# A change to a kernel

A Trainium2 kernel in Tile. Each change is traced through the code before it is run; then its result is given, and at the end why.

## The inputs

The reference program's inputs, by name, type and shape:

~~~text
x: float32 [3327, 256]
adj: float32 [3327, 3327]
L0_gnn_W1: float32 [64, 256]
L0_gnn_W2: float32 [64, 64]
L0_gnn_W3: float32 [64, 256]
L0_gnn_U1: float32 [2, 256, 256]
L0_gnn_U2: float32 [2, 256, 256]
L0_gnn_ln_g: float32 [256]
L0_gnn_ln_b: float32 [256]
L1_gnn_W_proj: float32 [256, 256]
L1_gnn_b_proj: float32 [256]
L1_gnn_W_gcn: float32 [256, 256]
L1_gnn_b_gcn: float32 [256]
L2_gnn_W: float32 [256, 256]
L2_gnn_a: float32 [512]
L3_gnn_W: float32 [256, 256]
L3_gnn_a: float32 [512, 1]
~~~

## The kernel

This version passes the check below. Parts that the changes do not touch are left out, as marked.

~~~python
import math
from contextlib import ExitStack
import concourse.bass as bass
import concourse.tile as tile
from concourse import bass_isa, mybir
from concourse.masks import make_identity
from concourse._compat import with_exitstack
F32 = mybir.dt.float32
BF16 = mybir.dt.bfloat16
I32 = mybir.dt.int32
U8 = mybir.dt.uint8
I8 = mybir.dt.int8
AF = mybir.ActivationFunctionType
ALU = mybir.AluOpType
AX = mybir.AxisListType
PSUM = bass.MemoryType.PSUM
DRAM = bass.MemoryType.DRAM
P = 128
N = 3327
NT = 26
NP = NT * P
LAST = N - (NT - 1) * P
D = 256
DA = 64
XW = D + 2
HB = NT // 2
QB = [range(0, 7), range(7, 14), range(14, 20), range(20, 26)]
SUB = 1664
ROUNDS = 5
ON_ACT = [2, 1, 1, 2, 1]
JB = 4
FG = 3
ALPHA = 4.5
ALPHA_LAST = 5.5
ONE = 2.0**23
LOG = ONE / math.log(2)
HALF_CHUNKS = [(0, 512), (512, 512), (1024, 512), (1536, 128)]
LAST_ROWS = [(0, LAST - LAST % 16), (LAST - LAST % 16, LAST)]
EPS = 1e-5
TOP_P = 0.9
TOP_K = 700
NEG = -9000000000000000.0
SLOPE = 0.2
GROUP = 3
CHUNKS = [(c, min(512, NP - c)) for c in range(0, NP, 512)]
QUADS = [list(range(j, min(j + 4, NT))) for j in range(0, NT, 4)]
def rows_of(it):
    return P if it < NT - 1 else LAST
# ... lines 49 to 72 left out
):
    nc = tc.nc
    const = ctx.enter_context(tc.tile_pool(name="const", bufs=1))
    small = ctx.enter_context(tc.tile_pool(name="small", bufs=4))
    ps_bufs = {}
    dram = ctx.enter_context(tc.tile_pool(name="dram", bufs=1, space=DRAM))
    ident = const.tile([P, P], F32, name="ident")
    make_identity(nc, ident)
    def ps_big():
        return ps_bufs["pool"].tile([P, 512], F32, tag="big", bufs=ps_bufs["big"], name="ps_big")
    def ps_small():
        return ps_bufs["pool"].tile([P, 512], F32, tag="small", bufs=ps_bufs["small"], name="ps_small")
    def ps_out():
        return ps_bufs["pool"].tile([P, D], F32, tag="out", bufs=2, name="ps_out")
    def bcast_row(ap, n, name, pool):
        t = pool.tile([P, n], F32, name=name)
        nc.sync.dma_start(t, bass.AP(tensor=ap.tensor, offset=ap.offset, ap=[[0, P], [1, n]]))
        return t
    def load_kxn(ap, name, pool):
        t = pool.tile([P, 2, D], F32, name=name)
        nc.sync.dma_start(t, ap.rearrange("(c p) n -> p c n", p=P))
        return t
    def row_t(src, pool, tag, bufs):
        ps = ps_small()
        for c in range(2):
            nc.tensor.transpose(ps[:, c * P : (c + 1) * P], src[:, c * P : (c + 1) * P], ident)
        t = pool.tile([P, 2, P], F32, tag=tag, bufs=bufs, name=tag)
        nc.scalar.copy(t.rearrange("p c r -> p (c r)"), ps[:, :D])
        return t
    def stats_of(dst, src):
        st = small.tile([P, 6], F32, name="bn_st")
        nc.vector.bn_stats(st, src)
        nc.vector.bn_aggr(dst, st)
    def rstd_all(mv, pool, name):
        r = pool.tile([P, NT], F32, name=name)
        nc.vector.tensor_scalar(r, mv[:, :, 1], EPS, None, ALU.add)
        nc.scalar.activation(r, r, AF.Sqrt)
        nc.vector.reciprocal(r, r)
        return r
    def normed(dst, src, mv, rstd, it, relu):
        nc.vector.tensor_scalar(dst, src, mv[:, it, 0:1], rstd[:, it : it + 1], ALU.subtract, ALU.mult)
        if relu:
            nc.vector.tensor_scalar(dst, dst, 0.0, None, ALU.max)
    def weighted_rows(w, wt_pool, rhs, ps, engines):
        for n, quad in enumerate(QUADS):
# ... lines 118 to 120 left out
            wt = wt_pool.tile([P, 512], F32, tag="wt", bufs=3, name="wt")
# ... lines 122 to 130 left out
    def keep_ties(val, t, mthr_of, eq, cs, accum=None):
        nc.vector.tensor_scalar(eq, val, t, None, ALU.is_equal)
        mthr = mthr_of(val)
        nc.vector.tensor_tensor_scan(cs, eq, eq, 0.0, ALU.add, ALU.max)
        nc.vector.scalar_tensor_tensor(eq, cs, mthr, eq, ALU.is_lt, ALU.mult)
        nc.vector.scalar_tensor_tensor(val, eq, t, val, ALU.mult, ALU.add, accum_out=accum)
    zz_d = dram.tile([NP, D], F32, name="zz_d")
    xf_d = dram.tile([NP, D], F32, name="xf_d")
    xf2_d = dram.tile([NP, D], F32, name="xf2_d")
    def layer0_general(l0):
        wp = l0.enter_context(tc.tile_pool(name="l0w", bufs=1))
        xp = l0.enter_context(tc.tile_pool(name="l0x", bufs=2))
        pp = l0.enter_context(tc.tile_pool(name="l0p", bufs=4))
        ap_ = l0.enter_context(tc.tile_pool(name="l0adj", bufs=3))
        jp = l0.enter_context(tc.tile_pool(name="l0junk", bufs=1))
        tp = l0.enter_context(tc.tile_pool(name="l0t", bufs=2))
        sp = l0.enter_context(tc.tile_pool(name="l0s", bufs=2))
        w1s = wp.tile([P, 2, DA], F32, name="w1s")
        nc.sync.dma_start(w1s, w1t.rearrange("(c p) n -> p c n", p=P))
        w2s = wp.tile([DA, 2 * DA], F32, name="w2s")
        w3s = wp.tile([P, 2, 2 * DA], F32, name="w3s")
# ... lines 152 to 154 left out
        u1s = wp.tile([P, 2, 2, D], F32, name="u1s")
        u2s = wp.tile([P, 2, 2, D], F32, name="u2s")
# ... lines 157 to 159 left out
        rr = wp.tile([P, NT], F32, name="rr")
        kt = wp.tile([P, NP], F32, name="kt")
        def x_tile(name):
            return xp.tile([P, NT, XW], F32, tag="x", name=name)
        h = x_tile("h0")
# ... lines 165 to 168 left out
        mv = wp.tile([P, NT, 2], F32, name="mv0")
        for it in range(NT):
            stats_of(mv[:, it, :], h[:, it, :D])
        rstd = rstd_all(mv, wp, "rstd0")
        def keys_of(xt, s, it):
            ps = ps_small()
            for c in range(2):
                nc.tensor.matmul(ps[:, :P], w3s[:, c, :], xt[:, c, :], start=(c == 0), stop=(c == 1))
            b = s * DA
            nc.scalar.copy(kt[b : b + DA, it * P : (it + 1) * P], ps[b : b + DA, :P])
        for it in range(NT):
# ... lines 180 to 182 left out
        def neighbours(s, it, xf):
            acc = ps_bufs["pool"].tile([P, XW], F32, tag="acc", name="acc")
            w = XW if s == 0 else D
            for hb in range(2):
                blk = ap_.tile([P, HB, P], F32, tag="blk", name="blk")
# ... lines 188 to 197 left out
            row = tp.tile([P, D], F32, tag="xf_row", name="xf_row")
# ... lines 199 to 202 left out
        def probabilities(s, it, xa):
# ... lines 204 to 207 left out
            t1 = tp.tile([DA, P], F32, tag="t1", name="t1")
# ... lines 209 to 211 left out
            q = tp.tile([P, P], F32, tag="q", name="q")
            nc.scalar.copy(q, ps[:, :P])
            p = pp.tile([P, NP], F32, tag="p", name="p")
# ... lines 215 to 221 left out
            nmax = small.tile([P, 1], F32, name="nmax")
            nc.vector.tensor_reduce(nmax, p[:, :N], AX.X, ALU.max, negate=True)
            z = small.tile([P, 1], F32, name="z")
# ... lines 225 to 229 left out
        def nucleus(ps_, on_act, between):
            g = len(ps_)
            t = sp.tile([P, GROUP], F32, tag="t", name="t")
            cand = sp.tile([P, GROUP], F32, tag="cand", name="cand")
            ncand = sp.tile([P, GROUP], F32, tag="ncand", name="ncand")
            f = sp.tile([P, GROUP], F32, tag="f", name="f")
            pm = sp.tile([P, GROUP], F32, tag="pm", name="pm")
            base = sp.tile([P, GROUP], F32, tag="base", name="base")
            ga = sp.tile([P, GROUP], F32, tag="ga", name="ga")
            sa = sp.tile([P, GROUP], F32, tag="sa", name="sa")
            nc.vector.memset(t, 2.0**-16)
            def mass(i):
                junk = jp.tile([P, NP], BF16, tag="junk_v", name="junk_v")
                nc.vector.scalar_tensor_tensor(
                    junk, ps_[i], cand[:, i : i + 1], ps_[i], ALU.is_ge, ALU.mult, accum_out=f[:, i : i + 1]
                )
            def mass_act(i):
                c = slice(i, i + 1)
                for func, acc in ((AF.Relu, ga), (AF.Sign, sa)):
                    junk = jp.tile([P, NP], BF16, tag="junk_a", name="junk_a")
                    nc.scalar.activation(junk, ps_[i], func, bias=ncand[:, c], accum_out=acc[:, c])
            def mass_act_end(i):
                c = slice(i, i + 1)
                nc.vector.tensor_scalar(sa[:, c], sa[:, c], float(NP), 0.5, ALU.add, ALU.mult)
                nc.vector.scalar_tensor_tensor(f[:, c], sa[:, c], cand[:, c], ga[:, c], ALU.mult, ALU.add)
            def take(c):
                nc.vector.scalar_tensor_tensor(
                    pm[:, c], f[:, c], TOP_P, cand[:, c], ALU.is_ge, ALU.mult
                )
                nc.vector.tensor_tensor(t[:, c], t[:, c], pm[:, c], ALU.max)
# ... lines 260 to 289 left out
        def keep_nucleus(p, t):
            def ties(val):
                sgt = small.tile([P, 1], F32, name="sgt")
                nc.vector.scalar_tensor_tensor(val, val, t, val, ALU.is_gt, ALU.mult, accum_out=sgt)
                rt = small.tile([P, 1], F32, name="rt")
                nc.vector.reciprocal(rt, t)
                nc.vector.tensor_scalar(sgt, sgt, -1.0, TOP_P, ALU.mult, ALU.add)
                nc.vector.tensor_scalar(sgt, sgt, rt, 1.0, ALU.mult, ALU.add)
                return sgt
            total = small.tile([P, 1], F32, name="total")
            eq = jp.tile([P, NP], BF16, tag="eq", name="eq")
            cs = jp.tile([P, NP], F32, tag="cs", name="cs")
# ... lines 302 to 305 left out
        xa, xf = h, h
        groups = [list(range(i, min(i + GROUP, NT))) for i in range(0, NT, GROUP)]
        for s in range(2):
            xa_next = x_tile("xa1") if s == 0 else None
# ... lines 310 to 312 left out
            for tiles in groups:
                ps_ = [probabilities(s, it, xa) for it in tiles]
                xft = {}
                def between(r):
                    if r % 9 == 4 and r // 9 < len(tiles):
                        it = tiles[r // 9]
                        xft[it] = neighbours(s, it, xf)
                on_act = [len(tiles) - 1] if len(tiles) > 1 else []
                t = nucleus(ps_, on_act, between)
                for i, it in enumerate(tiles):
                    if s == 0:
                        base = h[:, it, :D]
                    else:
                        base = tp.tile([P, D], F32, tag="base", name="base_row")
# ... lines 327 to 332 left out
                    else:
                        row = tp.tile([P, D], F32, tag="xa_row", name="xa_row")
# ... lines 335 to 343 left out
                    zrow = tp.tile([P, D], F32, tag="zrow", name="zrow")
# ... lines 345 to 349 left out
    def layers123_general(g):
        psum = g.enter_context(tc.tile_pool(name="psum_g", bufs=1, space=PSUM))
        ps_bufs.update(pool=psum, big=2, small=2)
        res = g.enter_context(tc.tile_pool(name="res", bufs=1))
        work = g.enter_context(tc.tile_pool(name="work", bufs=2))
        def ps_acc(k):
            return psum.tile([P, D + 1], F32, tag=f"acc{k % 4}", name=f"ps_acc{k % 4}")
        def resident(tag):
            return res.tile([P, NT, D], F32, tag=tag, name=tag)
        wps = load_kxn(w_proj, "wps", res)
        wgs = load_kxn(w_gcn, "wgs", res)
        g_b = bcast_row(ln_g, D, "g_b", res)
        b_b = bcast_row(ln_b, D, "b_b", res)
        bp = res.tile([P, 2], F32, name="bp")
        nc.sync.dma_start(bp, b_proj.rearrange("(c p) -> p c", p=P))
        bg = bcast_row(b_gcn, D, "bg", res)
        def weights_of(w, a, name):
            t = res.tile([P, 2, D + 2], F32, name=name)
            nc.sync.dma_start(t[:, :, :D], w.rearrange("(c p) n -> p c n", p=P))
            ab = work.tile([P, 2 * D], F32, tag="ab", bufs=1, name="ab")
            nc.sync.dma_start(ab, bass.AP(tensor=a.tensor, offset=a.offset, ap=[[0, P], [1, 2 * D]]))
            for c in range(2):
                for k in range(2):
                    junk = work.tile([P, D], F32, tag="junk_w", bufs=1, name="junk_w")
# ... lines 374 to 380 left out
        def rstd_of(mv, name, n):
            r = work.tile([P, 4], F32, tag=name, name=name)
            nc.vector.tensor_scalar(r[:, :n], mv[:, :n, 1], EPS, None, ALU.add)
            nc.scalar.activation(r[:, :n], r[:, :n], AF.Sqrt)
            nc.vector.reciprocal(r[:, :n], r[:, :n])
            return r
        def normed_t(src, mv, rstd, k):
            hr = work.tile([P, D], F32, tag="hr", name="hr")
            nc.vector.tensor_scalar(hr, src, mv[:, k, 0:1], rstd[:, k : k + 1], ALU.subtract, ALU.mult)
            ps = ps_small()
            for c in range(2):
                nc.tensor.transpose(ps[:, c * P : (c + 1) * P], hr[:, c * P : (c + 1) * P], ident)
            t = work.tile([P, 2, P], F32, tag="ht", name="ht")
            nc.scalar.activation(t.rearrange("p c r -> p (c r)"), ps[:, :D], AF.Relu)
            return t
        def stats_tile(name):
            return work.tile([P, 4, 2], F32, tag=name, name=name)
        xs = resident("xs")
        hz = resident("hz")
        nc.gpsimd.memset(xs[:, NT - 1, :], 0.0)
        gw = res.tile([P, NT, D + 1], F32, tag="rhs", bufs=1, name="gw")
# ... lines 402 to 410 left out
        for span in spans:
# ... lines 412 to 424 left out
            for k, it in enumerate(span):
# ... lines 426 to 433 left out
                h2 = work.tile([P, 2, P], F32, tag="h2", name="h2")
# ... lines 435 to 441 left out
        def feat_into(it, po):
            pre = work.tile([P, D], F32, tag="pre", name="pre")
            nc.vector.tensor_tensor(pre, po, bg, ALU.add)
            nc.vector.scalar_tensor_tensor(xn[:, it, :], pre, 0.0, xs[:, it, :], ALU.max, ALU.add)
        def load_adj_rows(pool, it, **kw):
            t = pool.tile([P, NP], F32, tag="adj", name="adj_rows", **kw)
            r = rows_of(it)
            if r < P:
                nc.vector.memset(t, 0.0)
            for r0, r1 in LAST_ROWS if r < P else [(0, P)]:
                nc.sync.dma_start(t[r0:r1, :N], adj[it * P + r0 : it * P + r1, :])
            return t
        with tc.tile_pool(name="l1g", bufs=2) as lg, tc.tile_pool(name="l1g1", bufs=1) as lg1:
            for it in range(NT):
                ar = load_adj_rows(lg, it)
                fl = lg1.tile([P, NP], F32, tag="fl", name="fl")
# ... lines 458 to 463 left out
                t = small.tile([P, 1], F32, name="tk_t")
                cand = small.tile([P, 1], F32, name="tk_cand")
                cnt = small.tile([P, 1], F32, name="tk_cnt")
                base = small.tile([P, 1], F32, name="tk_base")
                junk = lg1.tile([P, NP], BF16, tag="junk", name="junk")
# ... lines 469 to 481 left out
                def ties(val):
                    above = small.tile([P, 1], F32, name="above")
                    nc.vector.tensor_scalar(junk, val, t, None, ALU.is_gt, ALU.add, accum_out=above)
                    nc.vector.scalar_tensor_tensor(val, val, t, val, ALU.is_gt, ALU.mult)
                    nc.vector.tensor_scalar(above, above, -1.0, TOP_K + 1.0, ALU.mult, ALU.add)
                    return above
                eq = lg1.tile([P, NP], BF16, tag="eq", name="eq")
                cs = lg1.tile([P, NP], F32, tag="cs", name="cs")
# ... lines 490 to 493 left out
        def attention(xin, w, eye, finish):
            wh = res.tile([P, NT, D + 1], F32, tag="rhs", bufs=1, name="wh")
            nc.gpsimd.memset(wh[:, :, D:], 1.0)
            sd = res.tile([P, NT, 2], F32, tag="sd", name="sd")
# ... lines 498 to 511 left out
            with tc.tile_pool(name="att", bufs=2) as at, tc.tile_pool(name="att1", bufs=1) as at1:
                dk = at1.tile([P, NP], F32, name="dk")
# ... lines 514 to 520 left out
                low = at1.tile([P, 1], F32, name="low")
# ... lines 522 to 524 left out
                d2 = at1.tile([P, NT], F32, name="d2")
                nc.vector.tensor_scalar(d2, sd[:, :, 1], SLOPE, None, ALU.mult)
                if not eye:
                    part = at1.tile([P, D], F32, name="part")
# ... lines 529 to 532 left out
                    ones = at1.tile([P, P], F32, name="ones")
# ... lines 534 to 536 left out
                    whsum = at1.tile([P, D], F32, name="whsum")
                    nc.scalar.copy(whsum, ps[:, :D])
                def rows_ahead(span):
                    n = len(span)
                    top = at.tile([P, 4], F32, tag="top", name="top")
                    for k, it in enumerate(span):
                        pos = at.tile([P, NP], U8, tag="pos", name="pos_rows")
                        nc.sync.dma_start(pos, pos_d[it])
                        junk = at.tile([P, NP], BF16, tag="junk", bufs=1, name="junk")
# ... lines 546 to 558 left out
                    col = at.tile([P, 2, 4], F32, tag="col", name="col")
                    nc.vector.tensor_tensor(col[:, 0, :n], s, top[:, :n], ALU.subtract)
                    nc.vector.scalar_tensor_tensor(col[:, 1, :n], s, SLOPE, top[:, :n], ALU.mult, ALU.subtract)
                    out_ = at.tile([P, 2, 4 * P], F32, tag="sb", name="sb")
# ... lines 563 to 571 left out
                for i, span in enumerate(spans):
# ... lines 573 to 576 left out
                    for j0 in range(0, NT, JB):
                        nj = min(JB, NT - j0)
                        blk = at.tile([P, 4, JB, P], F32, tag="blk", bufs=3, name="blk_a")
# ... lines 580 to 583 left out
                        for j in range(nj):
# ... lines 585 to 588 left out
                            e1 = at.tile([P, 4 * P], F32, tag="e1", bufs=3, name="e1")
                            e2 = at.tile([P, 4 * P], F32, tag="e2", bufs=3, name="e2")
# ... lines 591 to 604 left out
                    for k, it in enumerate(span):
                        po = pos_[k]
                        den = work.tile([P, 1], F32, tag="den", name="den")
# ... lines 608 to 610 left out
                        else:
                            none = work.tile([P, 1], F32, tag="none", name="none")
# ... lines 613 to 617 left out
                            acc = work.tile([P, D], F32, tag="accs", name="accs")
# ... lines 619 to 621 left out
        def finish2(it, po, rden):
            nc.vector.scalar_tensor_tensor(xs[:, it, :], po, rden, xn[:, it, :], ALU.mult, ALU.add)
        attention(xn, w2l, True, finish2)
        def finish3(it, po, rden):
            v = work.tile([P, D], F32, tag="v", name="v")
            nc.vector.tensor_scalar(v, po, rden, None, ALU.mult)
            e = work.tile([P, D], F32, tag="ev", name="ev")
            nc.vector.tensor_scalar(e, v, 0.0, None, ALU.min)
            nc.scalar.activation(e, e, AF.Exp)
            nc.vector.scalar_tensor_tensor(v, v, 0.0, e, ALU.max, ALU.add)
            o = work.tile([P, D], F32, tag="o", name="o")
            nc.vector.scalar_tensor_tensor(o, v, -1.0, xs[:, it, :], ALU.add, ALU.add)
            for r0, r1 in LAST_ROWS if it == NT - 1 else [(0, P)]:
                nc.sync.dma_start(out[it * P + r0 : it * P + r1, :], o[r0:r1, :])
        attention(xs, w3l, False, finish3)
    left = const.tile([P, 2, 4, NT], F32, name="left")
    counts = const.tile([P, NT], F32, name="counts")
    pos_d = dram.tile([NT, P, NP], U8, name="pos_d")
    spans = [list(range(i, min(i + 4, NT))) for i in range(0, NT, 4)]
    minus_half = const.tile([P, 1], F32, name="minus_half")
    nc.vector.memset(minus_half, -0.5)
    def layers(fast):
        big = fast.enter_context(tc.tile_pool(name="big", bufs=1, reuse_waits="tile"))
        psf = fast.enter_context(tc.tile_pool(name="psum_f", bufs=1, space=PSUM))
        def ps_wide():
            return psf.tile([P, 2 * 512], F32, tag="wide", bufs=2, name="ps_wide")
        def ps_acc():
            return psf.tile([P, 512], F32, tag="acc", name="ps_acc0")
        def ps_out0():
            return psf.tile([P, 512], F32, tag="out", name="ps_out0")
        def ps_row():
            return psf.tile([P, 512], F32, tag="row", bufs=2, name="ps_row")
        def slot(tag, shape, name, dtype=F32):
            return big.tile(shape, dtype, tag=tag, name=name)
        def nodes(tags, w, name):
            ts = [slot(tag, [P, HB, w], f"{name}_{n}") for n, tag in enumerate(tags)]
            return lambda it: ts[it // HB][:, it % HB, :]
        def rows_to_load(it):
            return LAST_ROWS if it == NT - 1 else [(0, P)]
        def transposed(src, dst, relu=False):
            ps = ps_row()
            for c in range(2):
                nc.tensor.transpose(ps[:, c * P : (c + 1) * P], src[:, c * P : (c + 1) * P], ident)
            nc.scalar.activation(dst, ps[:, :D], AF.Relu if relu else AF.Copy)
        def norm_of(src, pool, name):
            mv = pool.tile([P, 2], F32, tag=name, bufs=3, name=name)
            stats_of(mv, src)
            nc.gpsimd.tensor_scalar(mv[:, 1:2], mv[:, 1:2], EPS, None, ALU.add)
            nc.gpsimd.tensor_tensor(mv[:, 1:2], mv[:, 1:2], minus_half, ALU.pow)
            return mv
        def scaled_by(dst, src, mv):
            nc.vector.tensor_scalar(dst, src, mv[:, 0:1], mv[:, 1:2], ALU.subtract, ALU.mult)
        def layer0(wp, mp, ap_, tp, sp):
            def turned(src, tag, bufs):
                t = tp.tile([P, 2, P], F32, tag=tag, bufs=bufs, name=tag)
                transposed(src, t.rearrange("p c r -> p (c r)"))
                return t
            q_d = dram.tile([2, NT, DA, P], F32, name="q_d")
            wkq = wp.tile([P, 2, 2, P], F32, name="wkq")
# ... lines 681 to 684 left out
            w12 = ap_.tile([P, 7 * P], F32, tag="blk", name="w12")
# ... lines 686 to 694 left out
            one8 = wp.tile([P, 8], F32, name="one8")
            nc.vector.memset(one8, 1.0)
            rr = wp.tile([P, NT], F32, name="rr")
            kt = slot("kt", [P, 2, NP // 2], "keys")
            below = slot("bl", [P, NP], "below")
            junk = mp.tile([P, NP], I8, name="junk_a")
            def e_slot(k):
                return slot(f"e{k}", [P, NP], f"e{k}")
            def u_tiles(s):
                pair = []
                for u, name in ((u1t, "u1s"), (u2t, "u2s")):
                    t = wp.tile([P, 2, D], F32, tag=name, name=name)
                    nc.sync.dma_start(t, u[s].rearrange("(c p) n -> p c n", p=P))
                    pair.append(t)
                return pair
            def keys_of(xt, s, it):
                ps = ps_row()
                f, i = divmod(it, HB)
                for c in range(2):
                    nc.tensor.matmul(ps[:, :P], wkq[:, f, c, :], xt[:, c, :], start=(c == 0), stop=(c == 1))
                b, o = f * DA, (1 - f) * DA
                nc.scalar.copy(kt[b : b + DA, s, i * P : (i + 1) * P], ps[b : b + DA, :P])
                qs = tp.tile([P, P], F32, tag="qs", name="qs")
                nc.scalar.copy(qs[o : o + DA, :], ps[o : o + DA, :P])
                nc.sync.dma_start(q_d[s, it], qs[o : o + DA, :])
# ... lines 720 to 724 left out
            for span in spans:
                n = len(span)
                mv = sp.tile([P, 4, 2], F32, tag="mv0", name="mv0")
# ... lines 728 to 739 left out
            def neighbours(s, it, xf):
                acc = ps_acc()
                w = XW if s == 0 else D
                for chunks in QB:
                    n = len(chunks)
                    blk = ap_.tile([P, 7, P], F32, tag="blk", name="blk")
# ... lines 746 to 757 left out
                row = tp.tile([P, D], F32, tag="xf_row", name="xf_row")
# ... lines 759 to 761 left out
            def weighted(s, it, e, norm, xa, xa_next, us):
                if s == 0:
                    base = h(it)[:, :D]
                else:
                    base = tp.tile([P, D], F32, tag="base", bufs=1, name="base_row")
                    nc.sync.dma_start(base, zz_d[it * P : (it + 1) * P, :])
                xf_in = tp.tile([P, D], F32, tag="xf_in", name="xf_in")
                nc.sync.dma_start(xf_in, (xf_d, xf2_d)[s][it * P : (it + 1) * P, :])
                po = ps_out0()[:, :D]
                def products(wt, j0, m):
                    for k in range(m):
                        jc = j0 + k
                        nc.tensor.matmul(
                            po, wt[:, k * P : (k + 1) * P], xa(jc)[:, :D], start=(jc == 0), stop=(jc == NT - 1)
                        )
                ready = None
                for j0 in range(0, NT, 8):
                    m = min(8, NT - j0)
                    pt = ps_wide()
                    for k in range(m):
                        jc = j0 + k
                        nc.tensor.transpose(pt[:, k * P : (k + 1) * P], e[:, jc * P : (jc + 1) * P], ident)
                    wt = tp.tile([P, 8 * P], F32, tag="wt", name="wt")
                    nc.scalar.copy(wt[:, : m * P], pt[:, : m * P])
                    if ready:
                        products(*ready)
                    ready = wt, j0, m
                    yield
                products(*ready)
                if s == 0:
                    row = xa_next(it)[:, :D]
                else:
                    row = tp.tile([P, D], F32, tag="xa_row", bufs=1, name="xa_row")
                nc.scalar.mul(row, po, norm)
                yield
                xt = turned(row, "xt", 2)
                xft = turned(xf_in, "xft", 2)
                yield
                pz = ps_row()
                for n, (lhs, u) in enumerate(((xft, us[0]), (xt, us[1]))):
                    for cc in range(2):
                        nc.tensor.matmul(
                            pz[:, :D], lhs[:, cc, :], u[:, cc, :],
                            start=(n == 0 and cc == 0), stop=(n == 1 and cc == 1),
                        )
                if s == 0:
                    keys_of(xt, 1, it)
                yield
                zrow = tp.tile([P, D], F32, tag="zrow", bufs=1, name="zrow")
                nc.vector.tensor_tensor(zrow, pz[:, :D], base, ALU.add)
                nc.sync.dma_start(zz_d[it * P : (it + 1) * P, :], zrow)
                yield
            PARTS = 4
            def group(s, tiles, xa, xf, xa_next, us, slots, products_of, also):
                g = len(tiles)
                es = []
                def sm(name, n=1):
                    return sp.tile([P, n, FG], F32, tag=name, name=name)
                z, nm = sm("z"), sm("nm")
                def evicted(e, pl, c0, cw, n, mx):
                    parts = [(slice(0, 2), cw, n)] if cw == 512 else [(0, cw, n), (1, cw - 1, n + 1)]
                    for f, w, k in parts:
                        nc.vector.tensor_scalar(
                            e.rearrange("p (f c) -> p f c", f=2)[:, f, c0 : c0 + w],
                            pl.rearrange("p (f c) -> p f c", f=2)[:, f, :w],
                            1.0, None, ALU.mult, ALU.max, accum_out=mx[:, k : k + 1],
                        )
                def scaled(i, e, mx):
                    nc.vector.tensor_reduce(nm[:, 0, i : i + 1], mx, AX.X, ALU.max, negate=True)
                    nc.scalar.activation(
                        e[:, :N], e[:, :N], AF.Exp, bias=nm[:, 0, i : i + 1], accum_out=z[:, 0, i : i + 1]
                    )
                    nc.gpsimd.memset(e[:, N:], 0.0)
                last = None
                for i, it in enumerate(tiles):
                    q = tp.tile([P, P], F32, tag="q", name="q")
# ... lines 838 to 841 left out
                    mx = sp.tile([P, 5], F32, tag="mx", name="mx")
# ... lines 843 to 858 left out
                G = slice(0, g)
                Z = z[:, 0, G]
# ... lines 861 to 901 left out
                nc.vector.scalar_tensor_tensor(v[:, 3, G], T[:, 0, G], 1.0, v[:, 3, G], ALU.is_le, ALU.add)
                yield
                st = sm("st", 4)
                m, d = sm("m", 2), sm("d", 2)
                a1, a2, ncand, ga, sa = sm("a1"), sm("a2"), sm("ncand"), sm("ga"), sm("sa")
                for r in range(ROUNDS):
                    on_act = list(range(g - ON_ACT[r], g)) if g > 1 else []
                    A = slice(on_act[0], g) if on_act else None
                    if on_act:
                        nc.vector.tensor_scalar(ncand[:, 0, A], v[:, 3, A], -1.0, None, ALU.mult)
                    if r >= ROUNDS - len(products_of):
                        also.append(neighbours(s, products_of[r - ROUNDS + len(products_of)], xf))
                    on_act2 = [(i, k) for i in on_act for k in range(2)]
                    on_dve = [i for i in range(g) if i not in on_act]
                    for part in range(PARTS):
                        for i, k in on_act2[part : part + 1]:
                            nc.scalar.activation(
# ... lines 919 to 921 left out
                        for i in on_dve[part : part + 1]:
# ... lines 923 to 925 left out
                            )
                        yield
                    if on_act:
                        nc.vector.scalar_tensor_tensor(sa[:, 0, A], sa[:, 0, A], float(NP), v[:, 3, A], ALU.add, ALU.mult)
# ... lines 930 to 944 left out
                    nc.vector.tensor_tensor(d[:, :, G], st[:, 2:4, G], st[:, 0:2, G], ALU.subtract)
                    al = ALPHA if r < ROUNDS - 1 else ALPHA_LAST
                    nc.vector.scalar_tensor_tensor(a1[:, 0, G], v[:, 3, G], -al, T[:, 0, G], ALU.mult, ALU.add)
                    nc.vector.scalar_tensor_tensor(a1[:, 0, G], a1[:, 0, G], 0.0, st[:, 0, G], ALU.max, ALU.subtract)
# ... lines 949 to 953 left out
                for i, it in enumerate(tiles):
                    e = es[i]
                    c = slice(i, i + 1)
                    w9 = sp.tile([P, 9], F32, tag="w9", name="w9")
                    run8 = sp.tile([P, 8], F32, tag="run8", name="run8")
                    kept8 = sp.tile([P, 8], F32, tag="kept8", name="kept8")
                    least = sp.tile([P, 1], F32, name="least")
# ... lines 961 to 965 left out
                    nc.vector.max(w9[:, 1:9], below)
                    yield
                    nc.vector.tensor_tensor(short, tc_[:, 0, c], bel[:, 0, c], ALU.subtract)
                    nc.vector.tensor_tensor_scan(run8, one8, w9[:, 0:8], short, ALU.mult, ALU.add)
# ... lines 970 to 983 left out
                    nc.vector.reciprocal(tot[:, 0, c], tot[:, 0, c])
                    yield
                    yield
                    also.append(weighted(s, it, e, tot[:, 0, c], xa, xa_next, us))
                    yield
            def overlapped(makers, apart):
                running, also, tick = [], [], 0
                makers = list(makers)
                while makers or running or also:
                    if makers and tick % apart == 0:
                        running.append((makers.pop(0)(also), True))
                    for gen in list(also):
                        if next(gen, "end") == "end":
                            also.remove(gen)
                    running.sort(key=lambda r: not r[1])
                    steps = [(gen, next(gen, "end")) for gen, _ in running]
                    running = [r for r in steps if r[1] != "end"]
                    tick += 1
            groups = [list(range(i, min(i + FG, NT))) for i in range(0, NT, FG)]
            xa1 = nodes(("a0", "a1"), D, "xa1")
            us0 = u_tiles(0)
            overlapped(
                [
                    lambda also, t=t: group(0, t, h, h, xa1, us0, lambda it: e_slot(it % 6), t, also)
                    for t in groups
                ],
                7 * PARTS,
            )
            xf = []
            for f in range(2):
                t = slot(f"e{2 + f}", [P, HB, D], f"xf{f}")
                nc.sync.dma_start(t, xf_d[f * HB * P : (f + 1) * HB * P, :].rearrange("(t p) d -> p t d", p=P))
                xf.append(t)
            us1 = u_tiles(1)
            def slots(it):
                k = it % 6
                return slot(f"h{k - 2}", [P, NP], f"e_h{k}") if k in (2, 3) else e_slot(k)
            def products_of(t):
                return [] if t is groups[-1] else t + groups[-1] if t is groups[-2] else t
            overlapped(
                [
                    lambda also, t=t: group(
                        1, t, xa1, lambda jc: xf[jc // HB][:, jc % HB, :], None, us1, slots,
                        products_of(t), also,
                    )
                    for t in groups
                ],
                7 * PARTS,
            )
            w_1 = [ap_.tile([P, 7 * P], F32, tag="blk", name=f"w_1{n}") for n in range(3)]
            wps, wgs = (t[:, : 2 * D].rearrange("p (c n) -> p c n", c=2) for t in w_1[:2])
            g_b, b_b, bp = w_1[2][:, :D], w_1[2][:, D : 2 * D], w_1[2][:, 2 * D : 2 * D + 2]
            for t, w in ((wps, w_proj), (wgs, w_gcn)):
                nc.sync.dma_start(t, w.rearrange("(c p) n -> p c n", p=P))
            for t, v in ((g_b, ln_g), (b_b, ln_b)):
                nc.sync.dma_start(t, bass.AP(tensor=v.tensor, offset=v.offset, ap=[[0, P], [1, D]]))
            nc.sync.dma_start(bp, b_proj.rearrange("(c p) -> p c", p=P))
            xs_ = nodes(("e2", "e3"), D, "xs")
            gw_ = nodes(("h0", "h1"), D, "gw")
            temps = slot("kt", [P, 4, 3, D], "temps")
            nc.gpsimd.memset(xs_(NT - 1), 0.0)
            for it in range(NT):
                for a, b in rows_to_load(it):
                    nc.sync.dma_start(xs_(it)[a:b], x[it * P + a : it * P + b])
                hz, ht, h2 = (temps[:, it % 4, n, :] for n in range(3))
                nc.sync.dma_start(hz, zz_d[it * P : (it + 1) * P, :])
                scaled_by(hz, hz, norm_of(hz, sp, "mv_z"))
                nc.gpsimd.tensor_tensor(hz, hz, g_b, ALU.mult)
                nc.gpsimd.tensor_tensor(xs_(it), xs_(it), b_b, ALU.add)
                nc.vector.tensor_tensor(xs_(it), xs_(it), hz, ALU.add)
                scaled_by(hz, xs_(it), norm_of(xs_(it), sp, "mv_1"))
                transposed(hz, ht, relu=True)
                ps = ps_row()
                for m in range(2):
                    for c in range(2):
                        nc.tensor.matmul(
                            ps[:, m * P : (m + 1) * P], wps[:, c, m * P : (m + 1) * P],
                            ht[:, c * P : (c + 1) * P], start=(c == 0), stop=(c == 1),
                        )
                for m in range(2):
                    nc.scalar.activation(
                        h2[:, m * P : (m + 1) * P], ps[:, m * P : (m + 1) * P], AF.Tanh, bias=bp[:, m : m + 1]
                    )
                ps = ps_row()
                for c in range(2):
                    nc.tensor.matmul(
                        ps[:, :D], h2[:, c * P : (c + 1) * P], wgs[:, c, :], start=(c == 0), stop=(c == 1)
                    )
                nc.scalar.copy(gw_(it), ps[:, :D])
            return xs_, gw_
        with ExitStack() as l0:
            wp = l0.enter_context(tc.tile_pool(name="f0w", bufs=1, reuse_waits="tile"))
            mp = l0.enter_context(tc.tile_pool(name="f0m", bufs=1, reuse_waits="tile"))
            ap_ = l0.enter_context(tc.tile_pool(name="f0adj", bufs=3, reuse_waits="tile"))
            tp = l0.enter_context(tc.tile_pool(name="f0t", bufs=2, reuse_waits="tile"))
            sp = l0.enter_context(tc.tile_pool(name="f0s", bufs=3, reuse_waits="tile"))
            xs, gw = layer0(wp, mp, ap_, tp, sp)
        late = fast.enter_context(tc.tile_pool(name="late", bufs=1, reuse_waits="tile"))
        def weights_of(w, a, name):
            t = late.tile([P, 2, D + 2], F32, name=name)
            nc.sync.dma_start(t[:, :, :D], w.rearrange("(c p) n -> p c n", p=P))
            ab = late.tile([P, 2 * D], F32, tag="ab", name="ab")
            nc.sync.dma_start(ab, bass.AP(tensor=a.tensor, offset=a.offset, ap=[[0, P], [1, 2 * D]]))
            for c in range(2):
                for k in range(2):
                    junk = late.tile([P, D], F32, tag="fin_a", bufs=2, name="junk_w")
# ... lines 1090 to 1096 left out
        bg = late.tile([P, D], F32, name="bg")
        nc.sync.dma_start(bg, bass.AP(tensor=b_gcn.tensor, offset=b_gcn.offset, ap=[[0, P], [1, D]]))
        class Entry:
            def __init__(self, name, w, wh, dk_tag, eye):
                self.w, self.wh, self.eye = w, wh, eye
                self.sd = late.tile([P, NT, 2], F32, name=f"sd{name}")
                self.d2 = late.tile([P, NT], F32, name=f"d2{name}")
                self.dk = slot(dk_tag, [P, NP], f"dk{name}")
                self.low = late.tile([P, 1], F32, name=f"low{name}")
                for it in range(NT):
                    nc.gpsimd.memset(wh(it)[:, D:], 1.0)
                if not eye:
                    self.part = late.tile([P, D], F32, name="part")
                    nc.gpsimd.memset(self.part, 0.0)
            def tile_in(self, it, src):
                hr = late.tile([P, D], F32, tag="hr", bufs=2, name="hr")
                scaled_by(hr, src, norm_of(src, late, "mv_a"))
                ht = late.tile([P, D], F32, tag="ht", bufs=2, name="ht")
# ... lines 1115 to 1125 left out
                if not self.eye:
                    r = rows_of(it)
                    nc.gpsimd.tensor_tensor(self.part[:r], self.part[:r], self.wh(it)[:r, :D], ALU.add)
            def spread(self, quad):
                pb = ps_spread()
                for k, jc in enumerate(quad):
                    nc.tensor.transpose(
                        pb[:, k * P : (k + 1) * P], self.sd[:, jc, 1:2].to_broadcast([P, P]), ident
                    )
                nc.scalar.copy(self.dk[:, quad[0] * P : (quad[-1] + 1) * P], pb[:, : len(quad) * P])
            def finish(self):
                dk, low = self.dk, self.low
                nc.vector.tensor_reduce(low, dk[:, :N], AX.X, ALU.min)
                nc.vector.tensor_scalar(low, low, -1.0, None, ALU.add)
                nc.vector.tensor_scalar(dk[:, :N], dk[:, :N], low, None, ALU.subtract)
                if not self.eye:
                    ones = late.tile([P, P], F32, name="ones")
                    nc.gpsimd.memset(ones, 1.0)
                    ps = ps_row()
                    nc.tensor.matmul(ps[:, :D], ones, self.part, start=True, stop=True)
                    self.whsum = late.tile([P, D], F32, name="whsum")
                    nc.scalar.copy(self.whsum, ps[:, :D])
        turn = [0]
        def ps_spread():
            turn[0] += 1
            return ps_acc() if turn[0] % 2 else ps_out0()
        xn = nodes(("a0", "a1"), D, "xn")
        places = [slot(f"e{4 + n}", [P, 2, HB * P], f"blk1_{n}") for n in range(2)]
        wh2_b = late.tile([P, HB, D + 1], F32, name="wh2_b")
        wh2_a = slot("kt", [P, HB, D + 1], "wh2_a")
        entry2 = Entry("2", w2l, lambda it: (wh2_a, wh2_b)[it // HB][:, it % HB, :], "bl", True)
        with tc.tile_pool(name="l1", bufs=2, reuse_waits="tile") as l1:
            po2 = None
            for it in range(NT):
# ... lines 1160 to 1180 left out
                pos = l1.tile([P, NP], U8, tag="pos", name="pos")
# ... lines 1182 to 1186 left out
                pre = late.tile([P, D], F32, tag="fin_a", bufs=2, name="pre")
                nc.vector.tensor_tensor(pre, po, bg, ALU.add)
                nc.vector.scalar_tensor_tensor(xn(it), pre, 0.0, xs(it), ALU.max, ALU.add)
        for it in range(NT):
# ... lines 1191 to 1194 left out
        def attention(entry, blks, exps, sbs, masks, finish):
# ... lines 1196 to 1198 left out
            def rows_ahead(span):
                n = len(span)
                top = late.tile([P, 4], F32, tag="top", bufs=2, name="top")
# ... lines 1202 to 1211 left out
            def scores_of(span, top):
# ... lines 1213 to 1221 left out
                col = late.tile([P, 2, 4], F32, tag="col", bufs=2, name="col")
# ... lines 1223 to 1235 left out
            for i, span in enumerate(spans):
# ... lines 1237 to 1269 left out
                for k, it in enumerate(span):
                    po = pos_[k]
                    den = late.tile([P, 1], F32, tag="den", bufs=2, name="den")
# ... lines 1273 to 1275 left out
                    else:
                        none = late.tile([P, 1], F32, tag="none", bufs=2, name="none")
# ... lines 1278 to 1282 left out
                        acc = late.tile([P, D], F32, tag="fin_a", bufs=2, name="accs")
# ... lines 1284 to 1293 left out
        exps.append(tuple(late.tile([P, 4 * P], F32, name=f"exp{q}") for q in range(2)))
# ... lines 1295 to 1298 left out
        def finish2(it, po, rden):
            nc.vector.scalar_tensor_tensor(xn(it), po, rden, xn(it), ALU.mult, ALU.add)
        attention(entry2, blks, exps, sbs, masks, finish2)
        for it in range(NT):
# ... lines 1303 to 1306 left out
        def finish3(it, po, rden):
            v = late.tile([P, D], F32, tag="fin_b", bufs=2, name="v")
            nc.vector.tensor_scalar(v, po, rden, None, ALU.mult)
            e = late.tile([P, D], F32, tag="fin_c", bufs=2, name="ev")
            nc.vector.tensor_scalar(e, v, 0.0, None, ALU.min)
            nc.scalar.activation(e, e, AF.Exp)
            nc.vector.scalar_tensor_tensor(v, v, 0.0, e, ALU.max, ALU.add)
            o = late.tile([P, D], F32, tag="fin_a", bufs=2, name="o")
            nc.vector.scalar_tensor_tensor(o, v, -1.0, xn(it), ALU.add, ALU.add)
            for a, b in rows_to_load(it):
                nc.sync.dma_start(out[it * P + a : it * P + b, :], o[a:b, :])
# ... lines 1318 to 1320 left out
    bad = small.tile([P, 2, NT], F32, name="bad")
    bad2 = small.tile([P, 2, NT], F32, name="bad2")
# ... lines 1323 to 1328 left out
    valid = small.tile([P, 1], F32, name="valid")
# ... lines 1330 to 1333 left out
    some = small.tile([P, 1], F32, name="some")
    nc.vector.tensor_reduce(some, bad, AX.XY, ALU.max)
    some_all = small.tile([P, 1], F32, name="some_all")
    nc.gpsimd.partition_all_reduce(some_all, some, P, bass_isa.ReduceOp.max)
    some_i = small.tile([P, 1], I32, name="some_i")
    nc.vector.tensor_copy(some_i, some_all)
    some_r = nc.values_load(some_i[0:1, 0:1], min_val=0, max_val=1)
    with tc.If(some_r > 0):
        with ExitStack() as l0:
            ps_bufs.update(pool=l0.enter_context(tc.tile_pool(name="psum_b", bufs=1, space=PSUM)), big=3, small=2)
# ... lines 1344 to 1349 left out
):
# ... lines 1351 to 1380 left out
    for name, a in arrays.items():
        a = np.ascontiguousarray(a)
        ins[f"in_{name}"] = a
        aps.append(nc.dram_tensor(f"in_{name}", a.shape, mybir.dt.from_np(a.dtype), kind="ExternalInput").ap())
    aps.append(nc.dram_tensor("out_x", (N, D), F32, kind="ExternalOutput").ap())
# ... lines 1386 to 1389 left out
~~~

## The check

Each version is built for the chip and then run in the instruction-level simulator with its race detector on. The run must end, and the outputs must be finite and agree with the reference within bounds. A version can fail by a data race, a semaphore race, a deadlock, NaN or inf, wrong values, a read of memory that it has not written, or a refusal by the build. The simulator fills memory that was never written with NaN and refuses most reads of bytes that still belong to an earlier tile. Tile gives a tile its slot at its first write; tiles of one tag take their slots in the order in which the code first writes them, while other ready work may be reordered; a deadlock over slots is found when the kernel is built.

## Change 1, to the kernel above

~~~diff
--- before.py
+++ after.py
@@ -986,10 +986,13 @@
                     yield
                     also.append(weighted(s, it, e, tot[:, 0, c], xa, xa_next, us))
                     yield
-            def overlapped(makers, apart):
+            def overlapped(makers, apart, later=(), when=None):
                 running, also, tick = [], [], 0
                 makers = list(makers)
-                while makers or running or also:
+                waiting = dict(enumerate(later))
+                while makers or running or also or waiting:
+                    for k in [k for k in waiting if when(k) <= tick]:
+                        also.append(waiting.pop(k))
                     if makers and tick % apart == 0:
                         running.append((makers.pop(0)(also), True))
                     for gen in list(also):
@@ -1020,16 +1023,6 @@
                 return slot(f"h{k - 2}", [P, NP], f"e_h{k}") if k in (2, 3) else e_slot(k)
             def products_of(t):
                 return [] if t is groups[-1] else t + groups[-1] if t is groups[-2] else t
-            overlapped(
-                [
-                    lambda also, t=t: group(
-                        1, t, xa1, lambda jc: xf[jc // HB][:, jc % HB, :], None, us1, slots,
-                        products_of(t), also,
-                    )
-                    for t in groups
-                ],
-                7 * PARTS,
-            )
             w_1 = [ap_.tile([P, 7 * P], F32, tag="blk", name=f"w_1{n}") for n in range(3)]
             wps, wgs = (t[:, : 2 * D].rearrange("p (c n) -> p c n", c=2) for t in w_1[:2])
             g_b, b_b, bp = w_1[2][:, :D], w_1[2][:, D : 2 * D], w_1[2][:, 2 * D : 2 * D + 2]
@@ -1042,7 +1035,7 @@
             gw_ = nodes(("h0", "h1"), D, "gw")
             temps = slot("kt", [P, 4, 3, D], "temps")
             nc.gpsimd.memset(xs_(NT - 1), 0.0)
-            for it in range(NT):
+            def entered(it):
                 for a, b in rows_to_load(it):
                     nc.sync.dma_start(xs_(it)[a:b], x[it * P + a : it * P + b])
                 hz, ht, h2 = (temps[:, it % 4, n, :] for n in range(3))
@@ -1050,9 +1043,11 @@
                 scaled_by(hz, hz, norm_of(hz, sp, "mv_z"))
                 nc.gpsimd.tensor_tensor(hz, hz, g_b, ALU.mult)
                 nc.gpsimd.tensor_tensor(xs_(it), xs_(it), b_b, ALU.add)
+                yield
                 nc.vector.tensor_tensor(xs_(it), xs_(it), hz, ALU.add)
                 scaled_by(hz, xs_(it), norm_of(xs_(it), sp, "mv_1"))
                 transposed(hz, ht, relu=True)
+                yield
                 ps = ps_row()
                 for m in range(2):
                     for c in range(2):
@@ -1064,12 +1059,26 @@
                     nc.scalar.activation(
                         h2[:, m * P : (m + 1) * P], ps[:, m * P : (m + 1) * P], AF.Tanh, bias=bp[:, m : m + 1]
                     )
+                yield
                 ps = ps_row()
                 for c in range(2):
                     nc.tensor.matmul(
                         ps[:, :D], h2[:, c * P : (c + 1) * P], wgs[:, c, :], start=(c == 0), stop=(c == 1)
                     )
                 nc.scalar.copy(gw_(it), ps[:, :D])
+                yield
+            overlapped(
+                [
+                    lambda also, t=t: group(
+                        1, t, xa1, lambda jc: xf[jc // HB][:, jc % HB, :], None, us1, slots,
+                        products_of(t), also,
+                    )
+                    for t in groups
+                ],
+                7 * PARTS,
+                [entered(it) for it in range(NT)],
+                lambda it: 7 * PARTS * (len(groups) - 1) + (3 * PARTS + it if it < NT - 2 else 14 * PARTS),
+            )
             return xs_, gw_
         with ExitStack() as l0:
             wp = l0.enter_context(tc.tile_pool(name="f0w", bufs=1, reuse_waits="tile"))
~~~

### Trace

1. The diff, hunk by hunk.
 - Hunk 1: `overlapped` gains `later` and `when`. A dict `waiting` of generators is moved into `also` once `when(k) <= tick`, and the loop also runs while `waiting` is non-empty. No buffer is touched.
 - Hunk 2: the layer-1 `overlapped([... group(1, ...)])` call is removed from its place before `w_1`.
 - Hunk 3: `for it in range(NT)` becomes the generator `entered(it)`. It touches `xs_` (tags e2, e3), `temps` (tag kt), `zz_d`, and `sp` tags mv_z and mv_1.
 - Hunk 4: two `yield`s are added, one after the gpsimd `xs_ + b_b` and one after `transposed`.
 - Hunk 5: a `yield` follows the Tanh activations and another follows `gw_(it)` (tags h0, h1). The `overlapped` call then stands here, with `later=[entered(it) ...]` and a `when` lambda.
 - Unchanged but now ahead of the layer-1 groups: the three `w_1` tiles (tag blk of `ap_`), their DMAs, `xs_`, `gw_`, `temps`, and `nc.gpsimd.memset(xs_(NT - 1), 0.0)`.

2. Scheduler loop. The first call passes no `later`, so `waiting` is `{}`, `when` is never called, and the first pass behaves as before. In the second call `len(groups)` is 9 (26 nodes by 3, the last group holding 2) and 7 * PARTS is 28. So `when(0)` = 28*8 + 12 = 236, `when(12)` = 248, `when(23)` = 259, and `when(24)` = `when(25)` = 224 + 56 = 280. The list comprehension over `waiting` is built before the pops, so popping is safe. `also` is iterated over a copy. The Python loop terminates.

3. Is `zz_d` row `it` written in code before `entered(it)` reads it? In `weighted` with s = 1, the row is written after four transpose steps and three further yields. Group 7 (nodes 21 to 23) starts at tick 196 and group 8 (24, 25) at tick 224. Rounds alone take 5 * 4 = 20 ticks, and the tail adds several yields per tile. The first read is at tick 236 and node 23's at 259, against an estimated write near 250. Several `yield`s in `group` lie in omitted lines, so the exact tick cannot be formed. The visible counts suggest a margin, and no fault is shown here.

4. `temps` in tag kt. The key tile `kt` is 2 * 1664 * 4 = 13312 bytes per partition and `temps` is 4*3*256*4 = 12288, so it fits the tag. `temps` is first written by `entered(0)` at tick 236, when its `hz` DMA is issued. The last user of the keys is the score stage of group 8, which starts at 224. Even if some of that stage were coded later, `temps` would only wait for it, and group 8's scores need nothing from `entered`. No cycle arises here.

5. `temps` ring under interleaving. `it % 4` gives four parts, and one `entered` starts per tick with four `yield`s. `entered(0)` is resumed at ticks 236 to 240, and at 240 `entered(4)` enters the same part 0. At tick 240 `entered(0)` is ahead in `also`; its fifth resume only finds the end. Its last read of `h2`, the matmul into `ps`, was issued at tick 239. The parts are not shared by live nodes in code order, and Tile orders the write after the read within the one tile. This closes.

6. `xs_` in e2 and e3. In layer 1, `xf` holds e2 and e3, written by DMA before the call, and `neighbours(1, ...)` reads it. `nc.gpsimd.memset(xs_(NT - 1), 0.0)` is now coded ahead of those reads and is the first write of the next e3 tile. With one buffer, that tile gets its slot after the last reader of `xf[1]`. `slots` sends k = 2, 3 to h0 and h1, so no layer-1 `e` tile is queued on e3 behind it. The memset waits, and other ready work may pass it. The neighbour products do not need `xs_`, so this alone is no cycle.

7. `gw_` in h0 and h1. Layer-1 tiles with `it % 6` of 2 or 3 use these tags; the last are nodes 20 (group 6, start 168) and 21 (group 7, start 196). `gw_` is first written in the last stage of `entered(0)`, about tick 239, and `gw_[1]` later still in `entered(13)`. Those first writes come after the ones of nodes 20 and 21, whose readers are `weighted` and do not need `gw_`. No cycle.

8. The blk tag. `ap_` is `tc.tile_pool(name="f0adj", bufs=3, reuse_waits="tile")`. `w_1 = [ap_.tile([P, 7 * P], F32, tag="blk", ...) for n in range(3)]` makes three tiles of that tag. Their first writes are the DMAs of `w_proj`, `w_gcn`, `ln_g`, `ln_b` and `b_proj`, which hunks 2 and 5 leave ahead of the moved `overlapped` call. Those three tiles therefore take all three slots once the layer-0 blocks are released.

9. Who asks for blk next? `neighbours` has, per chunk of `QB`, `blk = ap_.tile([P, 7, P], F32, tag="blk", name="blk")`, in the same pool and tag. With s = 1 it is appended by `also.append(neighbours(s, products_of[...], xf))`. `products_of(groups[0])` is [0, 1, 2], so group 0 appends it at rounds 2, 3 and 4, well before tick 236. Tiles of one tag are first written in code order, so node 0's first block is the fourth tile after the layer-0 ones and needs one of the three slots that the `w_1` tiles hold.

10. When is `w_1[0]` released? Its last accessor is the `wps` matmul in `entered(25)`: `ps[:, m * P : (m + 1) * P], wps[:, c, m * P : (m + 1) * P]`. `wgs` in `w_1[1]` and `g_b`, `b_b`, `bp` in `w_1[2]` are likewise read by every `entered` up to 25, so no slot of the three comes free earlier.

11. Does `entered(25)` need the blocked work? It reads `zz_d` row block 25 into `hz`. That block is written by `weighted(1, 25)`, whose `xf_in` is loaded from `xf2_d`, the layer-1 neighbour product. Node 25 is in `groups[-1]`, and `products_of(groups[-2])` includes it, so its product comes from `neighbours(1, 25)`, whose four blocks are also in tag blk. The line writing `xf2_d` is omitted, but the `xf_row` tile in `neighbours` and the read of `xf2_d` when s is 1 match. Even without that, `entered(0)` needs `neighbours(1, 0)` in the same way.

12. The cycle: the first layer-1 `blk` waits for release of one of the `w_1` tiles; that release waits for `entered(25)`; `entered(25)` waits for `zz_d`, then `xf2_d`, then a layer-1 `blk`. Reordering cannot help, since first writes within a tag keep code order. In the version before the change, the layer-1 `overlapped` stood ahead of the `w_1` DMAs, so the blocks came first and the weights followed.

13. Weighing. The suspicions over `temps`, `xs_` and `gw_` close, and the `zz_d` tick margin stays only estimated. The blk cycle depends on no timing and is met when slots are assigned, before any run. The forecast is a deadlock over slots found at the build.

Verdict before the run: it deadlocks (chance of passing: 4 in 100).

### Result

The version deadlocked.

~~~text
DeadlockException: Deadlock detected!
Tile base_row_7047 (needed by I-7048, InstDMACopy from kernel.py::767) is waiting for a slot of tag 'base' of pool 'f0t' (bufs=1); all of that tag's slots are held by base_row_6914.
Tile xs_0_6487 (needed by I-11590, InstDMACopy from kernel.py::1040) is waiting for a slot of tag 'e2' of pool 'big' (bufs=1); all of that tag's slots are held by xf0_6471.
Tile blk_6660 (needed by I-6661, InstDMACopy from kernel.py::746) is waiting for a slot of tag 'blk' (without tag= or offset=, a tile's tag is its name) of pool 'f0adj' (bufs=3); all of that tag's slots are held by w_10_6479, w_11_6480, w_12_6481.
Tile xs_1_6488 (needed by I-6492, InstMemset from kernel.py::1037) is waiting for a slot of tag 'e3' of pool 'big' (bufs=1); all of that tag's slots are held by xf1_6473.
Tile e4_8082 (needed by I-8171, InstMemset from kernel.py::834) is waiting for a slot of tag 'e4' (without tag= or offset=, a tile's tag is its name) of pool 'big' (bufs=1); all of that tag's slots are held by e4_6778.
Tile e5_8162 (needed by I-8238, InstMemset from kernel.py::834) is waiting for a slot of tag 'e5' (without tag= or offset=, a tile's tag is its name) of pool 'big' (bufs=1); all of that tag's slots are held by e5_6858.
Tile e0_8658 (needed by I-8743, InstMemset from kernel.py::834) is waiting for a slot of tag 'e0' (without tag= or offset=, a tile's tag is its name) of pool 'big' (bufs=1); all of that tag's slots are held by e0_7354.
Tile xa_row_7277 (needed by I-7278, InstActivation from kernel.py::795) is waiting for a slot of tag 'xa_row' (without tag= or offset=, a tile's tag is its name) of pool 'f0t' (bufs=1); all of that tag's slots are held by xa_row_7166.
Tile e1_8734 (needed by I-8823, InstMemset from kernel.py::834) is waiting for a slot of tag 'e1' (without tag= or offset=, a tile's tag is its name) of pool 'big' (bufs=1); all of that tag's slots are held by e1_7430.
[cut]
~~~

## Trying a fix

Steps 8 to 12 found this fault: `blk_6660` finds all three slots of tag `blk` held by `w_10_6479`, `w_11_6480` and `w_12_6481`. The list is cut. The weights' first writes must follow every layer-1 block in code; deferring them into `entered(0)` needs no extra space.

~~~diff
--- before.py
+++ after.py
@@ -1027,9 +1027,10 @@
             wps, wgs = (t[:, : 2 * D].rearrange("p (c n) -> p c n", c=2) for t in w_1[:2])
             g_b, b_b, bp = w_1[2][:, :D], w_1[2][:, D : 2 * D], w_1[2][:, 2 * D : 2 * D + 2]
-            for t, w in ((wps, w_proj), (wgs, w_gcn)):
-                nc.sync.dma_start(t, w.rearrange("(c p) n -> p c n", p=P))
-            for t, v in ((g_b, ln_g), (b_b, ln_b)):
-                nc.sync.dma_start(t, bass.AP(tensor=v.tensor, offset=v.offset, ap=[[0, P], [1, D]]))
-            nc.sync.dma_start(bp, b_proj.rearrange("(c p) -> p c", p=P))
+            def load_w_1():
+                for t, w in ((wps, w_proj), (wgs, w_gcn)):
+                    nc.sync.dma_start(t, w.rearrange("(c p) n -> p c n", p=P))
+                for t, v in ((g_b, ln_g), (b_b, ln_b)):
+                    nc.sync.dma_start(t, bass.AP(tensor=v.tensor, offset=v.offset, ap=[[0, P], [1, D]]))
+                nc.sync.dma_start(bp, b_proj.rearrange("(c p) -> p c", p=P))
             xs_ = nodes(("e2", "e3"), D, "xs")
             gw_ = nodes(("h0", "h1"), D, "gw")
@@ -1037,4 +1038,6 @@
             nc.gpsimd.memset(xs_(NT - 1), 0.0)
             def entered(it):
+                if it == 0:
+                    load_w_1()
                 for a, b in rows_to_load(it):
                     nc.sync.dma_start(xs_(it)[a:b], x[it * P + a : it * P + b])
@@ -1078,5 +1081,5 @@
                 7 * PARTS,
                 [entered(it) for it in range(NT)],
-                lambda it: 7 * PARTS * (len(groups) - 1) + (3 * PARTS + it if it < NT - 2 else 14 * PARTS),
+                lambda it: 7 * PARTS * (len(groups) - 1) + (5 * PARTS + it if it < NT - 2 else 14 * PARTS),
             )
             return xs_, gw_
~~~

The weights are now written at tick 244, 48 ticks after group 7 starts. Its five rounds append the last layer-1 products, so their blocks likely precede the weights. Node 23 enters at 267 and ends before 280, keeping the four `temps` parts apart. The later start also widens the `zz_d` margin. Left-out yields could still put a block or a `zz_d` write too late, but the visible counts favour a pass. Chance of passing: 82 in 100.

The patched version passed the check.

The run confirms that the slot deadlock is gone and the outputs agree; the patched version was not run on a chip. The patch cures the fault. The try's "must follow every layer-1 block" holds while the three weight tiles share the tag `blk` and are loaded together; a slot left to the blocks, or a tag of the weights' own where space allows, would also break this cycle. It gives up 8 ticks of the planned overlap for nodes 0 to 23. The step from `3 * PARTS` to `5 * PARTS` guessed at left-out yields, and no run tested it alone, so it is not proven necessary.

## Why change 1 failed

Two rules decide the case: tiles of one tag are first written in code order, as the check states, and a slot comes free only after the last access to its tile. Before the change, the layer-1 `overlapped` stood ahead of the weights' DMAs, so every layer-1 block came first. The order after the change cannot be built, so the fault does not depend on timing.

On a chip. The build stops while the instructions are being ordered, so no program exists and nothing reaches a chip.

The trace in hindsight. The forecast of a deadlock at the build was right. Steps 8 to 10 decided it, and steps 11 and 12 close the loop; these hold. Step 7 names only `weighted` as reader of the score tiles; `scaled` in `group` reads them too, and it does not need `gw_` either.

The message also bears out step 6: `xs_1_6488` waits for `xf1_6473`, likely as a follower of the `blk` cycle, since the patched version leaves that memset where it was and passes. Step 11 rests in part on a left-out line for the store into `xf2_d` and says so. Step 3's "estimated write near 250" is a guess over hidden yields. The first build stopped, and the patched version reads `zz_d` 8 ticks later for nodes 0 to 23.

To carry over. When a loop is moved behind the first writes of tiles that share its pool tag, count the slots and check whether those tiles' last reader depends on the moved loop.
